# A change to a kernel

A Trainium2 kernel in raw Bass. Each change is traced through the code before it is run; then its result is given, and at the end why.

## The inputs

From the reference program:

~~~python
kernel_name = 'mk_xattn_ffn_d2_seqx_r4_efc2e9'
~~~

The reference program's inputs, by name, type and shape:

~~~text
x: float32 [2, 512, 1024]
ctx_4096: float32 [2, 1024, 1024]
L0_xattn_x1_scale: float32 [1]
L0_xattn_x1_zp: float32 [1]
L0_xattn_x2_scale: float32 [1]
L0_xattn_x2_zp: float32 [1]
L0_ffn_W_res: float32 [16, 1024]
L0_ffn_W_pre: float32 [4, 1024]
L0_ffn_W_post: float32 [4, 1024]
L0_ffn_H_res_base: float32 [4, 4]
L0_ffn_H_pre_base: float32 [4]
L0_ffn_H_post_base: float32 [4]
L0_ffn_gate: float32 [1]
L0_ffn_W_branch: float32 [256, 256]
L1_xattn_Wq: float32 [1024, 1024]
L1_xattn_bq: float32 [1024]
L1_xattn_Wk: float32 [1024, 1024]
L1_xattn_bk: float32 [1024]
L1_ffn_gate_w: float32 [2752, 1024]
L1_ffn_up_w: float32 [2752, 1024]
L1_ffn_down_w: float32 [1024, 2752]
L1_ffn_gate_a: float32 [16, 1024]
L1_ffn_gate_b: float32 [2752, 16]
L1_ffn_up_a: float32 [16, 1024]
L1_ffn_up_b: float32 [2752, 16]
L1_ffn_down_a: float32 [16, 2752]
L1_ffn_down_b: float32 [1024, 16]
~~~

## The kernel

This version passes the check below. Parts that the changes do not touch are left out, as marked.

~~~python
from contextlib import ExitStack
import concourse.bass as bass
from concourse import mybir
P = 128
B, S, D = 2, 512, 1024
T = B * S
POS = 1024
NT = T // P
BT = S // P
KD = D // P
KP = POS // P
NST, CST = 4, D // 4
NLOG = NST * NST + 2 * NST
SINK_ITERS, SINK_TAU = 50, 0.1
RMS_EPS, LN_EPS = 1.1920929e-07, 1e-05
HID, RANK = 2752, 16
HT = -(-HID // P)
HTAIL = HID - (HT - 1) * P
HALF = 512
QHALF = 128.0
MAGIC = 1.5 * 2.0 ** 23
WS = 64.0
# ... lines 23 to 27 left out
class Engine:
    def __init__(self, sem, fixed, rate, work):
        self.sem, self.count, self.items = sem, 0, []
        self.fixed, self.rate, self.work, self.clock = fixed, rate, work, 0.0
    def start(self, waits):
        return max([self.clock] + [finished[id(s), v] + 0.1 for s, v in waits])
    def do(self, ins, *waits, mark=True, work=None):
        self.items.append((waits, ins, (self.sem, 1) if mark else None))
        self.count += bool(mark)
        self.clock = self.start(waits) + self.fixed + self.rate * (self.work if work is None else work)
        finished[id(self.sem), self.count] = self.clock
        return self.sem, self.count
    def dma(self, slot, out, in_, *waits, work=1024):
        self.items.append((waits, lambda e: e.dma_start(out, in_), (slot.sem, 16)))
# ... lines 42 to 48 stand in the diff
        seen = {}
        for waits, ins, mark in self.items:
            for sem, value in waits:
                if seen.get(id(sem), 0) < value:
                    eng.wait_ge(sem, value)
                    seen[id(sem)] = value
            i = ins(eng)
            if mark:
                i.then_inc(*mark)
class Slot:
    busy = 0.0
    def __init__(self, sem):
        self.sem, self.count = sem, 0
class Ring:
    def __init__(self, bufs):
        self.free = [(buf, ()) for buf in bufs]
    def take(self):
        while not self.free:
            yield None
        return self.free.pop(0)
    def give(self, buf, *marks):
        self.free.append((buf, marks))
    def retire(self, *bufs):
        marks = []
        for buf in bufs:
            while buf not in [b for b, _ in self.free]:
                yield None
            n = [b for b, _ in self.free].index(buf)
            marks += self.free.pop(n)[1]
        return marks
def interleave(*tasks):
    ready = [[-lead, n, task, lead] for n, (task, lead) in enumerate(tasks)]
    asleep = []
    while ready:
        turn = min(ready, key=lambda t: (t[0], t[1]))
        try:
            mark = next(turn[2])
        except StopIteration:
            ready.remove(turn)
            mark = ()
# ... lines 89 to 99 left out
def build(nc, x, ctx, ctx_t, consts, small_w, w_branch, wq, wk, bqk, gate_w, gate_tail, up_w,
          up_tail, down_w, down_tail, gate_a, gate_bt, up_a, up_bt, down_a, down_bt, out_t):
    stack = ExitStack()
    with stack:
# ... lines 104 to 107 left out
        X = sb("X", [P, NT, D], F32)
        XT = sb("XT", [P, B, 2, KD, S], F16)
        POOL = sb("POOL", [P, 56 * 1024], F16)
        STG = sb("STG", [P, 3, D], F32)
        LORA = sb("LORA", [P, 2 * D + 2 * HID], F16)
        SM = sb("SM", [P, 320], F32)
        BST = sb("BST", [P, NT, 2, 6], F32)
        CST_ = sb("CST_", [P, NLOG + 5], F32)
# ... lines 116 to 120 left out
        H = region(0, 32).bitcast(F32).rearrange("p (g d) -> p g d", g=NT)
        Q1T = [region(16 * b + 8, 8).bitcast(BF16).rearrange("p (k t) -> p k t", k=KD) for b in range(B)]
        Q1 = [region(16 * b, 8).bitcast(BF16).rearrange("p (g d) -> p g d", g=BT) for b in range(B)]
        PT = [region(16 * b, 16).rearrange("p (s k t) -> p s k t", s=2, k=KD) for b in range(B)]
        Q2 = [region(32 + 16 * b, 16).bitcast(BF16).rearrange("p (k n) -> p k n", k=KP) for b in range(B)]
        M = region(32, 32).rearrange("p (k s n) -> p s k n", s=2, k=KD)
        CN = [region(at, 32).rearrange("p (s k n) -> p s k n", s=2, k=KP) for at in (32, 0)]
        H4 = region(32, 32).bitcast(F32).rearrange("p (g d) -> p g d", g=NT)
        WQ = region(64, 32).rearrange("p (s k n) -> p s k n", s=2, k=KD)
        WK = [region(96, 16).rearrange("p (k n) -> p k n", k=KD),
# ... lines 131 to 143 left out
        STAGE = [STG[:, i, :] for i in range(3)] + \
                [XT[:, 0, 0, 4 * i:4 * (i + 1), :].rearrange("p k t -> p (k t)").bitcast(F32) for i in range(2)]
        HTT = [XT[:, 0, 1, 4 * i:4 * (i + 1), :].rearrange("p k t -> p (k t)")
               .rearrange("p (s k t) -> p s k t", s=2, k=KD) for i in range(2)]
        SMALL = LORA[:, 0:7 * 1024].bitcast(F32)
        C2 = SMALL[:, 0:1024]
        XPT = SMALL[:, 1280:1536].bitcast(F16).rearrange("p (s k t) -> p s k t", s=2, k=2)
        WB = SMALL[:, 1536:2048].bitcast(F16).rearrange("p (s k c) -> p s k c", s=2, k=2)
        WSM = SMALL[:, 2048:2048 + KD * NLOG].bitcast(F16).rearrange("p (s k c) -> p s k c", s=2, k=KD)
# ... lines 153 to 155 left out
        LG = SMALL[:, 3072:3072 + NT * NLOG].rearrange("p (g c) -> p g c", g=NT)
# ... lines 157 to 162 left out
        PAIR = [stack.enter_context(nc.psum_tensor(f"PAIR{i}", [P, 2 * HALF], F32)) for i in range(4)]
# ... lines 164 to 166 left out
        MV = SM[:, 16:32].rearrange("p (g c) -> p g c", c=2)
        VE, SQ, RST, NMR, NT1, RN, CTX_, ROWX = (SM[:, 32 + 8 * i:40 + 8 * i] for i in range(8))
        BQ16 = SM[:, 96:112].bitcast(F16).rearrange("p (k c) -> p k c", k=KD)
        BQF = SM[:, 112:128].rearrange("p (v k) -> p v k", v=2)
# ... lines 171 to 175 left out
        PRE, POST = SM[:, 192:224], SM[:, 224:256]
        PX, RX, RX2, PR = (SM[:, 256 + 8 * i:264 + 8 * i] for i in range(4))
# ... lines 178 to 181 left out
        dve = Engine(sem("s_dve"), 0.07, 0.00104, 16)
        act = Engine(sem("s_act"), 0.2, 0.00083, D)
        pool = Engine(sem("s_pool"), 0.1, 0.00095, D)
        sp = Engine(sem("s_sp"), 0.0, 0.0, 0)
        pairs = Ring([0, 1, 2, 3])
        stg = Ring(range(5))
        stg_slot = [Slot(sem(f"s_stg{i}")) for i in range(5)]
        x_slot = [Slot(sem(f"s_x{g}")) for g in range(NT)]
        cst_slot, smw_slot, bqk_slot = Slot(sem("s_cst")), Slot(sem("s_smw")), Slot(sem("s_bqk"))
        out_slot = [Slot(sem(f"s_out{i}")) for i in range(2)]
        def mm3(dst, l_hi, l_lo, r_hi, r_lo, first, last, *waits, work=HALF):
            pe.do(lambda e: e.matmul(dst, l_hi, r_hi, start=first, stop=False), *waits, mark=False, work=work)
            pe.do(lambda e: e.matmul(dst, l_hi, r_lo, start=False, stop=False), mark=False, work=work)
            return pe.do(lambda e: e.matmul(dst, l_lo, r_hi, start=False, stop=last), mark=last, work=work)
        load_consts = sp.dma(cst_slot, CST_[:, :], consts)
# ... lines 197 to 206 left out
        s1, z1, s2, z2, gt = (CST_[:, NLOG + i:NLOG + i + 1] for i in range(5))
        V = dve.do
        V(lambda e: e.reciprocal(col(RQ1), s1), load_consts)
        V(lambda e: e.reciprocal(col(RQ2), s2))
        V(lambda e: e.tensor_scalar(col(ZD1), z1, -QHALF, None, ALU.add))
        V(lambda e: e.tensor_scalar(col(ZD2), z2, -QHALF, None, ALU.add))
# ... lines 213 to 218 left out
        def load(key, src, rows=P):
            s, free = yield from stg.take()
            arrived[key] = (s, STAGE[s][0:rows, :], sp.dma(stg_slot[s], STAGE[s][0:rows, :], src, *free))
            yield free[0] if free else load_consts
        def staged(key):
            while key not in arrived:
                yield None
            yield arrived[key][2]
            return arrived[key]
        def need(marks, key):
            while (key not in marks) if isinstance(marks, dict) else (len(marks) <= key):
# ... lines 230 to 244 stand in the diff
                yield from load(("wk", k), wk[k * P:(k + 1) * P, :])
        def rsqrt(dst, src, t1, w, mul=None):
            a = act.do(lambda e: e.activation(t1, src, ACT.Sqrt), w, work=8)
            yield a
            a = V(lambda e: e.reciprocal(dst, t1), a)
            yield a
            a = V(lambda e: e.tensor_tensor(t1, dst, dst, ALU.mult), a)
            yield a
            a = V(lambda e: e.tensor_tensor(t1, t1, src, ALU.mult), a)
            yield a
            a = V(lambda e: e.tensor_scalar(t1, t1, -0.5, 1.5, ALU.mult, ALU.add), a)
            yield a
            return V(lambda e: e.tensor_tensor(dst, dst, t1, ALU.mult), a)
        def layer_norm_terms(tiles, ready):
            for g in tiles:
                w = yield from need(ready, g)
                yield w
                for h in range(2):
                    a = V(lambda e, g=g, h=h: e.bn_stats(BST[:, g, h, :], X[:, g, h * HALF:(h + 1) * HALF]),
                          w, work=HALF)
                yield a
                a = V(lambda e, g=g: e.bn_aggr(MV[:, g, :], BST[:, g, :, :].rearrange("p h c -> p (h c)")), a)
                yield a
            g0, g1 = tiles[0], tiles[-1] + 1
            a = V(lambda e: e.tensor_scalar(VE[:, g0:g1], MV[:, g0:g1, 1], LN_EPS, None, ALU.add), a)
            yield a
            a = yield from rsqrt(RST[:, g0:g1], VE[:, g0:g1], NT1[:, g0:g1], a)
            yield a
            a = V(lambda e: e.scalar_tensor_tensor(NMR[:, g0:g1], MV[:, g0:g1, 0], -1.0, RST[:, g0:g1],
                                                   ALU.mult, ALU.mult), a)
            yield a
            return a
        def normalise(dst, g, *waits):
            return act.do(lambda e: e.activation(dst, X[:, g, :], ACT.Identity, bias=NMR[:, g:g + 1],
                                                 scale=RST[:, g:g + 1]), *waits)
        def quantise(tile, src, dst, scale, zero, *waits):
            a = act.do(lambda e: e.activation(tile, src, ACT.Relu, bias=zero, scale=scale), *waits)
            yield a
            a = V(lambda e: e.tensor_scalar(tile, tile, 255.0, MAGIC, ALU.min, ALU.add), a, work=HALF)
# ... lines 284 to 291 stand in the diff
                q2_done[b, k] = a
        def quant_tile(b, t, st):
            g = b * BT + t
            i, free = yield from stg.take()
            a = normalise(STAGE[i], g, st, *free)
            yield a
            a = yield from quantise(STAGE[i], STAGE[i], Q1[b][:, t, :], col(RQ1), z1, a, quant_consts)
            stg.give(i, a)
            yield a
            pr, free = yield from pairs.take()
            dst = PAIR[pr][:, 0:HALF].bitcast(BF16).rearrange("p (k t) -> p k t", k=KD)
            for k in range(KD):
                m = pe.do(lambda e, k=k: e.transpose(dst[:, k, :], Q1[b][:, t, k * P:(k + 1) * P],
                                                     IDB[:, :]), a, idb, *free, mark=(k == KD - 1), work=P)
            q1_pe[g] = m
            yield m
            a = act.do(lambda e: e.activation(Q1T[b][:, :, t * P:(t + 1) * P], dst, ACT.Copy), m)
            pairs.give(pr, a)
            q1t_done[g] = a
        def quant_x():
            for g in range(0, NT, 2):
# ... lines 313 to 320 stand in the diff
        c2_read = []
        def quant_product(b):
            pr, free = yield from pairs.take()
            for k in range(KP):
                q = yield from need(q2_done, (b, k))
                yield q
                for h in range(2):
                    a = pe.do(lambda e, h=h, k=k, pr=pr: e.matmul(
                        PAIR[pr][:, h * HALF:(h + 1) * HALF], ONES16[:, :],
                        Q2[b][:, k, h * HALF:(h + 1) * HALF], start=(k == 0), stop=(k == KP - 1)),
                        q, ones, *free, mark=(k == KP - 1))
            yield a
            c2 = V(lambda e, pr=pr: e.tensor_scalar(C2, PAIR[pr][:, :], col(ZD1), col(NS12),
                                                    ALU.mult, ALU.mult), a, quant_consts, *c2_read, work=D)
            pairs.give(pr, c2)
            for t in range(BT):
                yield (yield from need(q1t_done, b * BT + t))
            pr, free = yield from pairs.take()
            for t in range(BT):
                for k in range(KD):
                    a = pe.do(lambda e, t=t, k=k, pr=pr: e.matmul(
                        PAIR[pr][:, t:t + 1], Q1T[b][:, k, t * P:(t + 1) * P], ONES16[:, 0:1],
                        start=(k == 0), stop=(k == KD - 1)), q1t_done[b * BT + t], *free,
                        mark=(k == KD - 1), work=P)
# ... lines 345 to 348 left out
            pairs.give(pr, a)
            ctd = V(lambda e: e.tensor_scalar(ct, ct, col(KDD), None, ALU.add), a, c2)
            for t in range(BT):
                g = b * BT + t
                pr, free = yield from pairs.take()
                for k in range(KD):
                    for h in range(2):
                        a = pe.do(lambda e, t=t, k=k, h=h, pr=pr: e.matmul(
                            PAIR[pr][:, h * HALF:(h + 1) * HALF], Q1T[b][:, k, t * P:(t + 1) * P],
                            Q2[b][:, k, h * HALF:(h + 1) * HALF], start=(k == 0), stop=(k == KD - 1)),
                            *free, mark=(k == KD - 1 and h == 1))
                prod_pe[g] = a
                r = V(lambda e, g=g: e.scalar_tensor_tensor(X[:, g, :], C2, CTX_[:, g:g + 1], X[:, g, :],
                                                            ALU.add, ALU.add), ctd, work=D)
                c2_read[:] = [r]
                yield a
                r = V(lambda e, g=g, pr=pr: e.scalar_tensor_tensor(X[:, g, :], PAIR[pr][:, :], col(S12),
                                                                   X[:, g, :], ALU.mult, ALU.add), a, r, work=D)
                pairs.give(pr, r)
                x1[g] = r
        def transpose_tile(src, dst, w, free):
            pr, pfree = yield from pairs.take()
            for k in range(KD):
                a = pe.do(lambda e, k=k, pr=pr: e.transpose(
                    PAIR[pr][:, k * P:(k + 1) * P], src[:, k * P:(k + 1) * P], IDF[:, :]),
                    w, idf, *pfree, mark=(k == KD - 1), work=4 * P)
            yield a
            ps = PAIR[pr][:, :].rearrange("p (k t) -> p k t", k=KD)
            hi = act.do(lambda e: e.activation(dst[:, 0], ps, ACT.Copy), a, *free)
            yield hi
            lo = V(lambda e: e.tensor_tensor(dst[:, 1], ps, dst[:, 0], ALU.subtract), hi, work=D)
# ... lines 380 to 396 stand in the diff
                for n in range(KD):
                    for d in range(KD):
                        for first, last, wt in ((d == 0, False, wt_hi), (False, d == KD - 1, wt_lo)):
                            a = pe.do(lambda e, n=n, d=d, pr=pr, wt=wt, base=base, c0_=c0_, first=first,
# ... lines 401 to 407 stand in the diff
            for psv, dst in ((vp, VV), (up, UF)):
                s = V(lambda e, psv=psv, dst=dst: e.tensor_copy(dst, psv[:, :, 0]), a)
                yield s
                s = V(lambda e, psv=psv, dst=dst: e.tensor_tensor(dst, psv[:, :, 1], dst, ALU.add), s)
                yield s
            pairs.give(pr, s)
            s = V(lambda e: e.tensor_scalar(VV, VV, 1.0 / WS / 32.0, None, ALU.mult), s)
            s = V(lambda e: e.tensor_copy(U16[:, :, 0], UF), s)
            yield s
            bias[0] = V(lambda e: e.tensor_tensor(U16[:, :, 1], UF, U16[:, :, 0], ALU.subtract), s)
        def m_product():
            for xt in range(KD):
                if xt == 2:
                    yield from bias_products()
# ... lines 422 to 435 stand in the diff
                hi = act.do(lambda e, xt=xt, pr=pr: e.activation(M[:, 0, xt, :], PAIR[pr][:, :], ACT.Copy,
                                                                 scale=1.0 / WS / WS), a, q2_free)
                yield hi
                lo = V(lambda e, xt=xt, pr=pr: e.scalar_tensor_tensor(
                    M[:, 1, xt, :], PAIR[pr][:, :], 1.0 / WS / WS, M[:, 0, xt, :], ALU.mult,
                    ALU.subtract), hi, work=D)
                pairs.give(pr, lo)
                m_lo[xt] = lo
        sp.dma(smw_slot, SMF, small_w)
        smw = sp.dma(smw_slot, WBF, w_branch)
        bqk_in = sp.dma(bqk_slot, BQF, bqk)
        small = {}
        def small_weights():
            yield smw
            a = act.do(lambda e: e.activation(WSM[:, 0, :, :], SMF, ACT.Copy, scale=WS), smw, work=NLOG * KD)
            small["wsm"] = V(lambda e: e.scalar_tensor_tensor(
                WSM[:, 1, :, :].rearrange("p k c -> p (k c)"), SMF.rearrange("p k c -> p (k c)"), WS,
                WSM[:, 0, :, :].rearrange("p k c -> p (k c)"), ALU.mult, ALU.subtract), a, work=NLOG * KD)
            a = act.do(lambda e: e.activation(WB[:, 0, :, :], WBF, ACT.Copy, scale=WS), smw, work=HALF)
            yield a
            small["wb"] = V(lambda e: e.scalar_tensor_tensor(WB[:, 1, :, :], WBF, WS, WB[:, 0, :, :],
                                                             ALU.mult, ALU.subtract), a, work=HALF)
            dg_free[:] = [small["wb"]]
        for v in range(2):
            a = V(lambda e, v=v: e.tensor_copy(BQ16[:, :, 2 * v], BQF[:, v, :]), bqk_in)
            bq_done = V(lambda e, v=v: e.tensor_tensor(BQ16[:, :, 2 * v + 1], BQF[:, v, :],
                                                       BQ16[:, :, 2 * v], ALU.subtract), a)
        a = V(lambda e: e.tensor_tensor(PX, BQF[:, 0, :], BQF[:, 1, :], ALU.mult), bqk_in)
        px = V(lambda e: e.tensor_reduce(col(TMP), PX, AX.X, ALU.add), a)
        a = act.do(lambda e: e.activation(col(GATE), gt, ACT.Exp, scale=-1.0), load_consts, work=1)
        a = V(lambda e: e.tensor_scalar(col(GATE), col(GATE), 1.0, None, ALU.add), a)
        a = V(lambda e: e.reciprocal(col(GATE), col(GATE)), a)
        V(lambda e: e.tensor_scalar(col(OMG), col(GATE), -1.0, 1.0, ALU.mult, ALU.add), a)
        gate = V(lambda e: e.tensor_scalar(col(GSC), col(GATE), 1.0 / SINK_SCALE, None, ALU.mult), a)
        a = pe.do(lambda e: e.matmul(PAIR[0][:, 0:1], ONESF[:, :], col(TMP), start=True, stop=True), px, ones)
        c0 = V(lambda e: e.tensor_copy(col(C0), PAIR[0][:, 0:1]), a)
# ... lines 472 to 509 stand in the diff
            g0, g1 = b * BT, (b + 1) * BT
            n16 = BT * NST
            zp, ze = ZP[:, b * NE:(b + 1) * NE], ZE[:, b * NE:(b + 1) * NE]
            rs, rr = RS[:, b * n16:(b + 1) * n16], RR[:, b * n16:(b + 1) * n16]
            zp4 = zp.rearrange("p (i g j) -> p i g j", i=NST, g=BT)
            for i in range(NST):
                s = V(lambda e, i=i: e.tensor_scalar(zp4[:, i, :, :], LG[:, g0:g1, NST * i:NST * (i + 1)],
# ... lines 517 to 525 left out
            s = V(lambda e: e.tensor_reduce(rs, red(zp), AX.X, ALU.max), s, work=NE)
            yield s
            s = V(lambda e: e.tensor_tensor(flat(zp), flat(zp), bcast(rs), ALU.subtract), s, work=NE)
# ... lines 529 to 531 left out
            s = V(lambda e: e.tensor_reduce(rs, red(ze), AX.X, ALU.add), s, work=NE)
# ... lines 533 to 535 left out
            s = V(lambda e: e.tensor_tensor(flat(zp), flat(zp), bcast(rr), ALU.subtract), s, work=NE)
            yield s
            red, bcast, flat = column
            s = V(lambda e: e.tensor_reduce(rs, red(zp), AX.X, ALU.max), s, work=NE)
            yield s
            s = V(lambda e: e.tensor_tensor(flat(zp), flat(zp), bcast(rs), ALU.subtract), s, work=NE)
            yield s
            s = act.do(lambda e: e.activation(ze, zp, ACT.Exp, scale=0.5), s, work=NE)
# ... lines 544 to 563 left out
        def stream_weights(b):
            lg = yield from need(lg_done, b)
            g0, g1 = b * BT, (b + 1) * BT
            n16 = BT * NST
            px_, rx_ = PX[:, g0:g1], PR[:, g0:g1]
            for n, dst in enumerate((PRE, POST)):
                dst = dst[:, b * n16:(b + 1) * n16]
                d3 = dst.rearrange("p (g c) -> p g c", c=NST)
                src = LG[:, g0:g1, NST * NST + NST * n:NST * NST + NST * (n + 1)]
                bc = [P, BT, NST]
                s = V(lambda e, src=src: e.tensor_reduce(px_, src, AX.X, ALU.max), lg, px)
                yield s
                s = V(lambda e, src=src, d3=d3: e.tensor_tensor(d3, src, px_.unsqueeze(2).to_broadcast(bc),
                                                                ALU.subtract), s)
                yield s
                s = act.do(lambda e, dst=dst: e.activation(dst, dst, ACT.Exp), s, work=n16)
                yield s
                s = V(lambda e, d3=d3: e.tensor_reduce(px_, d3, AX.X, ALU.add), s)
                yield s
                s = V(lambda e: e.reciprocal(rx_, px_), s)
                yield s
                s = V(lambda e, d3=d3: e.tensor_tensor(d3, d3, rx_.unsqueeze(2).to_broadcast(bc), ALU.mult), s)
                yield s
            soft[b] = V(lambda e: e.tensor_scalar(POST[:, b * n16:(b + 1) * n16], POST[:, b * n16:(b + 1) * n16],
                                                  1.0 / WS, None, ALU.mult), s)
        dg_free, xpt_free, x2, y_pe = [], [], {}, {}
        def branch_product(b):
            sw = yield from need(soft, b)
            for t in range(BT):
                g = b * BT + t
                def h(n, g=g):
                    return H[:, g, n * CST:(n + 1) * CST]
                for n in range(NST):
                    a = act.do(lambda e, g=g, n=n: e.activation(DG[:, n, :], IDF[:, :], ACT.Copy,
                                                                scale=PRE[:, NST * g + n:NST * g + n + 1]),
                               sw, idf, *dg_free, work=P)
                yield a
                pr, free = yield from pairs.take()
                for k in range(2):
                    for n in range(NST):
                        a = pe.do(lambda e, k=k, n=n, pr=pr, h=h: e.matmul(
                            PAIR[pr][:, k * P:(k + 1) * P], h(n)[:, k * P:(k + 1) * P], DG[:, n, :],
                            start=(n == 0), stop=(n == NST - 1)), a, h_done[g], *free, mark=(n == NST - 1),
                            work=4 * P)
                dg_free[:] = [a]
                yield a
                xp = PAIR[pr][:, 0:2 * P].rearrange("p (k t) -> p k t", k=2)
                hi = act.do(lambda e, xp=xp: e.activation(XPT[:, 0, :, :], xp, ACT.Copy), a, *xpt_free, work=2 * P)
                yield hi
                lo = V(lambda e, xp=xp: e.tensor_tensor(XPT[:, 1, :, :], xp, XPT[:, 0, :, :],
                                                        ALU.subtract), hi, work=2 * P)
                yield lo
                for k in range(2):
                    a = mm3(PAIR[pr][:, HALF:HALF + CST], XPT[:, 0, k, :], XPT[:, 1, k, :], WB[:, 0, k, :],
                            WB[:, 1, k, :], k == 0, k == 1, lo, small["wb"], work=CST)
                xpt_free[:] = [a]
                y_pe[g] = (a, pr)
                yield a
# ... lines 622 to 647 left out
        def third_norm(b):
            m_done = yield from need(m_pe, KD - 1)
            gone = [m_done]
# ... lines 651 to 654 left out
            for g in range(b * BT, (b + 1) * BT):
                st = yield from layer_norm_terms([g], x2)
# ... lines 657 to 662 left out
        def project(b):
# ... lines 664 to 668 left out
            for t in range(BT):
                ts = slice(t * P, (t + 1) * P)
                for k in range(KD):
# ... lines 672 to 674 left out
                    a = pe.do(lambda e, t=t, k=k, ts=ts, pr=pr: e.matmul(
                        PAIR[pr][:, 2 * t:2 * t + 2], XT[:, b, 1, k, ts], U16[:, k, :],
                        start=False, stop=(k == KD - 1)), mark=(k == KD - 1), work=P)
# ... lines 678 to 680 left out
            s = V(lambda e: e.tensor_tensor(cb, cp[:, :, 1], cb, ALU.add), s)
            pairs.give(pr, s)
            s = V(lambda e: e.tensor_scalar(cb, cb, 1.0 / WS, col(C0), ALU.mult, ALU.add), s, c0)
            ctk[b] = V(lambda e: e.tensor_scalar(cb, cb, 1.0 / 32.0, None, ALU.mult), s)
            for n in range(0, KD, 2):
                pr, free = yield from pairs.take()
                for m in (n, n + 1):
                    dst = PAIR[pr][:, (m - n) * HALF:(m - n + 1) * HALF]
                    for k in range(KD):
                        ms = slice(m * P, (m + 1) * P)
                        a = mm3(dst, M[:, 0, k, ms], M[:, 1, k, ms], XT[:, b, 0, k, :], XT[:, b, 1, k, :],
# ... lines 692 to 694 left out
                for m in (n, n + 1):
                    ps = PAIR[pr][:, (m - n) * HALF:(m - n + 1) * HALF]
                    f = act.do(lambda e, m=m, ps=ps: e.activation(ps, ps, ACT.Identity, scale=1.0 / 32.0,
                                                                  bias=VV[:, m:m + 1]), a, work=HALF)
                    hi = act.do(lambda e, m=m, ps=ps: e.activation(PT[b][:, 0, m, :], ps, ACT.Copy), f,
                                tr3[b], work=HALF)
                    lo = V(lambda e, m=m, ps=ps: e.tensor_tensor(PT[b][:, 1, m, :], ps, PT[b][:, 0, m, :],
                                                                 ALU.subtract), hi, work=HALF)
                pairs.give(pr, lo)
                pt_pe[b], pt_done[b] = a, lo
            done[f"project {b}"] = a
        done = {}
        ct_done, cn_done, e_done, rsum, at_done, at_pe, av_pe, x3 = ({} for _ in range(8))
        def attention_loads():
            for what, b, room in (("ct", 0, "M"), ("ct", 1, "scores 0"), ("cn", 0, "project 1"),
                                  ("cn", 1, "scores 1")):
                if room == "M":
                    free = yield from need(m_pe, KD - 1)
                    while not retired:
# ... lines 714 to 727 stand in the diff
                                room_made[what, b])
                    yield hi
                    lo = V(lambda e, t=t, dst=dst, k=k: e.tensor_tensor(dst[:, 1, k, :], t, dst[:, 0, k, :],
                                                                        ALU.subtract), hi, work=D)
                    stg.give(i, lo)
                    (ct_done if what == "ct" else cn_done)[b, k] = lo
        def scores(b):
            for t in range(BT):
                g = b * BT + t
                ts = slice(t * P, (t + 1) * P)
                pr, free = yield from pairs.take()
                for k in range(KD):
# ... lines 740 to 742 left out
                    for h in range(2):
                        cs = slice(h * HALF, (h + 1) * HALF)
                        a = mm3(PAIR[pr][:, cs], PT[b][:, 0, k, ts], PT[b][:, 1, k, ts], CT[:, 0, k, cs],
                                CT[:, 1, k, cs], k == 0, k == KD - 1, pt_done[b], c, *free)
                    yield (pe.sem, pe.count)
                tasks_e.append(weights(b, t, pr, a))
            done[f"scores {b}"] = a
        tasks_e = []
        def weights(b, t, pr, a):
            g = b * BT + t
            s = V(lambda e: e.tensor_reduce(MXS[:, g:g + 1], PAIR[pr][:, :], AX.X, ALU.max), a, work=D)
            s = V(lambda e: e.tensor_tensor(MXS[:, g:g + 1], MXS[:, g:g + 1], CTK[:, g:g + 1],
                                            ALU.add), s, ctk[b])
            s = V(lambda e: e.tensor_tensor(BIA[:, g:g + 1], CTK[:, g:g + 1], MXS[:, g:g + 1],
                                            ALU.subtract), s)
# ... lines 758 to 760 left out
            pairs.give(pr, s)
# ... lines 762 to 764 left out
        def spread():
            for g in range(NT):
                b, t = g // BT, g % BT
                e = yield from need(e_done, g)
                yield e
                gone = m_pe[KD - 1] if b == 0 else (yield from need(av_pe, t))
                at_pe[g], at_done[g] = yield from transpose_tile(
                    Y[b][:, t, :], AT[:, :, :, t * P:(t + 1) * P], e, [gone])
        def attend(b):
            for t in range(BT):
# ... lines 775 to 779 left out
                for k in range(KP):
# ... lines 781 to 783 left out
                    for h in range(2):
                        cs = slice(h * HALF, (h + 1) * HALF)
# ... lines 786 to 801 left out
        def fourth_norm():
            for g in range(NT):
                b, t = g // BT, g % BT
                st = yield from layer_norm_terms([g], x3)
# ... lines 806 to 811 left out
        GRP = 3
        lf = {}
        def load_factor(name, dst, src, which, scale, free):
            width = src.shape[1]
            for n0 in range(0, width, D):
                n1 = min(n0 + D, width)
                s, sfree = yield from stg.take()
                st = STAGE[s][0:GRP * 32, 0:n1 - n0]
                z = pool.do(lambda e, st=st: e.memset(st, 0.0), *sfree)
                yield z
                for q in range(GRP):
                    got = sp.dma(stg_slot[s], STAGE[s][32 * q:32 * q + RANK, 0:n1 - n0], src[:, n0:n1], z,
                                 work=RANK)
                yield got
                hi = V(lambda e, st=st, n0=n0, n1=n1: e.tensor_scalar(
# ... lines 827 to 829 left out
                lo = V(lambda e, s=s, n0=n0, n1=n1, lw=lw: e.scalar_tensor_tensor(
# ... lines 831 to 834 left out
        def load_factors():
            while "cn" not in [key[0] for key in arrived]:
                yield None
            gone = yield from need(x2, NT - 1)
# ... lines 839 to 842 left out
        def prep_chunks(src, dst, fa, fb, nk, width, kp, dst_free, factor_done, fa_cols, fb_cols):
            s, free = yield from stg.take()
            st = STAGE[s][0:kp, 0:nk * width].rearrange("p (k c) -> p k c", k=nk)
            got = sp.dma(stg_slot[s], st, src, *free)
# ... lines 847 to 858 left out
            hi = act.do(lambda e, st=st: e.activation(dst[0:kp, 0, :, :], st, ACT.Copy), w, *dst_free,
                        work=nk * width)
            yield hi
            lo = V(lambda e, st=st: e.tensor_tensor(dst[0:kp, 1, :, :], st, dst[0:kp, 0, :, :],
# ... lines 863 to 913 left out
        def hidden():
            for n in range(2 * HT):
                j, up = n // 2, n % 2
                width = P if j < HT - 1 else HTAIL
                _, pr, a = yield from need(products, n)
                yield a
                if up:
# ... lines 921 to 924 left out
                    hi = act.do(lambda e, up_ps=up_ps, j=j, width=width: e.activation(
                        HIDT[0:width, j, 0, :], up_ps, ACT.Copy), r)
                    yield hi
                    lo = V(lambda e, up_ps=up_ps, j=j, width=width: e.tensor_tensor(
# ... lines 929 to 939 left out
        def prepare_down():
            gone = yield from need(done, "folds 0")
# ... lines 942 to 961 left out
        def residual_transposed():
            gu_pe = yield from need(slab_pe, 2 * HT - 1)
            for m in range(KD):
                if m:
                    yield (yield from need(down_pe, m - 1))
                pr, free = yield from pairs.take()
                for g in range(NT):
                    a = pe.do(lambda e, g=g, m=m, pr=pr: e.transpose(
                        PAIR[pr][:, g * P:(g + 1) * P], X[:, g, m * P:(m + 1) * P], IDF[:, :]),
                        *free, mark=(g == NT - 1), work=4 * P)
                yield a
                r = act.do(lambda e, m=m, pr=pr: e.activation(XT3[:, m, :], PAIR[pr][:, :], ACT.Copy), a, gu_pe)
                pairs.give(pr, r)
                xt3_done[m] = r
        def down():
            for m in range(KD):
                pr, free = yield from pairs.take()
                sl = (m + 1) % 2
                for k in range(HT):
# ... lines 981 to 983 left out
                    for b in range(B):
                        bs = slice(b * S, (b + 1) * S)
                        a = mm3(PAIR[pr][:, b * HALF:(b + 1) * HALF], DWN[sl][0:kp, 0, k, :],
# ... lines 987 to 990 left out
                results.append((pr, a))
        results = []
        def store():
            for m in range(KD):
                pr, a = yield from need(results, m)
                xt3 = yield from need(xt3_done, m)
                yield a
                for h in range(2):
                    hs = slice(h * HALF, (h + 1) * HALF)
                    r = V(lambda e, m=m, pr=pr, hs=hs: e.scalar_tensor_tensor(
                        XT3[:, m, hs], PAIR[pr][:, hs], 1.0 / (HS * WS), XT3[:, m, hs], ALU.mult, ALU.add),
                        a, xt3, work=HALF)
                    stored.append(sp.dma(out_slot[0], out_t[m * P:(m + 1) * P, hs], XT3[:, m, hs], r, work=HALF))
# ... lines 1004 to 1018 stand in the diff
        block = stack.enter_context(nc.Block())
        @block.sync
        def _(eng):
            sp.run(eng)
            eng.wait_ge(*stored[-1])
        @block.gpsimd
        def _(eng):
            pool.run(eng)
        @block.scalar
        def _(eng):
            act.run(eng)
        @block.vector
        def _(eng):
            dve.run(eng)
        @block.tensor
        def _(eng):
            pe.run(eng)
def kernel(**inputs):
# ... lines 1037 to 1040 left out
    x, ctx = a["x"].reshape(T, D), a["ctx_4096"]
# ... lines 1042 to 1044 left out
    small = np.concatenate([a["L0_ffn_W_res"], a["L0_ffn_W_pre"], a["L0_ffn_W_post"]])
# ... lines 1046 to 1074 left out
~~~

## The check

Each version is built for the chip and then run in the instruction-level simulator with its race detector on. The run must end, and the outputs must be finite and agree with the reference within bounds. A version can fail by a data race, a semaphore race, a deadlock, NaN or inf, wrong values, a read of memory that it has not written, or a refusal by the build. The simulator fills memory that was never written with NaN and refuses most reads of bytes that still belong to an earlier tile.

## Change 1, to the kernel above

~~~diff
--- before.py
+++ after.py
@@ -42,7 +42,7 @@
         slot.count += 16
         begin = self.start(waits)
         self.clock = begin + 0.05
-        Slot.busy = max(Slot.busy, begin) + work * 0.0021
+        Slot.busy = max(Slot.busy, begin) + work * 0.0016
         finished[id(slot.sem), slot.count] = Slot.busy + 2.0
         return slot.sem, slot.count
     def run(self, eng):
@@ -230,15 +230,13 @@
                 yield None
             return marks[key]
         x_in = {}
+        for g in range(BT):
+            x_in[g] = sp.dma(x_slot[g], X[:, g, :], x[g * P:(g + 1) * P, :])
         def early_loads():
-            for g in range(BT):
-                x_in[g] = sp.dma(x_slot[g], X[:, g, :], x[g * P:(g + 1) * P, :])
-            yield x_in[0]
             for k in range(KP):
                 yield from load(("q", 0, k), ctx[0, k * P:(k + 1) * P, :])
-                if k % 2:
-                    g = BT + k // 2
-                    x_in[g] = sp.dma(x_slot[g], X[:, g, :], x[g * P:(g + 1) * P, :])
+            for g in range(BT, NT):
+                x_in[g] = sp.dma(x_slot[g], X[:, g, :], x[g * P:(g + 1) * P, :])
             for k in range(KP):
                 yield from load(("q", 1, k), ctx[1, k * P:(k + 1) * P, :])
                 yield from load(("wq", k), wq[k * P:(k + 1) * P, :])
@@ -284,8 +282,8 @@
             yield a
             return pool.do(lambda e: e.tensor_scalar(dst, tile, 1.0, -(MAGIC + QHALF), ALU.mult, ALU.add), a)
         q2_done, q1_pe, q1t_done, prod_pe, x1 = {}, {}, {}, {}, {}
-        def quant_context(b):
-            for k in range(KP):
+        def quant_context(b, odd):
+            for k in range(odd, KP, 2):
                 i, t, got = yield from staged(("q", b, k))
                 a = yield from quantise(t, t, Q2[b][:, k, :], col(RQ2), z2, got, quant_consts)
                 stg.give(i, a)
@@ -313,8 +311,8 @@
                 st = yield from layer_norm_terms([g, g + 1], x_in)
                 for n in (g, g + 1):
                     quant_tiles.append(quant_tile(n // BT, n % BT, st))
-        def in_turn(tasks, total):
-            for n in range(total):
+        def in_turn(tasks, total, first=0, step=1):
+            for n in range(first, total, step):
                 task = yield from need(tasks, n)
                 yield from task
         quant_tiles = []
@@ -380,17 +378,16 @@
             pairs.give(pr, lo)
             return a, lo
         w_done, m_pe, m_lo, bias = {}, {}, {}, {}
-        def split_weights():
+        def split_weights(name, hi_of, lo_of):
             for d in range(KD):
-                for name, hi_t, lo_t in (("wq", WQ[:, 0, d, :], WQ[:, 1, d, :]),
-                                         ("wk", WK[0][:, d, :], WK[1][:, d, :])):
-                    i, t, got = yield from staged((name, d))
-                    hi = act.do(lambda e, t=t, hi_t=hi_t: e.activation(hi_t, t, ACT.Copy, scale=WS), got)
-                    yield hi
-                    lo = V(lambda e, t=t, lo_t=lo_t, hi_t=hi_t: e.scalar_tensor_tensor(
-                        lo_t, t, WS, hi_t, ALU.mult, ALU.subtract), hi, work=D)
-                    stg.give(i, lo)
-                w_done[d] = lo
+                hi_t, lo_t = hi_of[:, d, :], lo_of[:, d, :]
+                i, t, got = yield from staged((name, d))
+                hi = act.do(lambda e, t=t, hi_t=hi_t: e.activation(hi_t, t, ACT.Copy, scale=WS), got)
+                yield hi
+                lo = V(lambda e, t=t, lo_t=lo_t, hi_t=hi_t: e.scalar_tensor_tensor(
+                    lo_t, t, WS, hi_t, ALU.mult, ALU.subtract), hi, work=D)
+                stg.give(i, lo)
+                w_done[name, d] = lo
         def bias_products():
             pr, free = yield from pairs.take()
             for base, wt_hi, wt_lo, c0_ in ((0, WK[0], WK[1], 0), (HALF, WQ[:, 0], WQ[:, 1], 2)):
@@ -401,7 +398,7 @@
                                       last=last: e.matmul(
                                 PAIR[pr][:, base + 2 * n:base + 2 * n + 2], wt[:, d, n * P:(n + 1) * P],
                                 BQ16[:, d, c0_:c0_ + 2], start=first, stop=last),
-                                w_done[KD - 1], bq_done, *free, mark=last, work=P)
+                                w_done["wq", KD - 1], w_done["wk", KD - 1], bq_done, *free, mark=last, work=P)
                     yield a
             vp = PAIR[pr][:, 0:2 * KD].rearrange("p (k c) -> p k c", c=2)
             up = PAIR[pr][:, HALF:HALF + 2 * KD].rearrange("p (k c) -> p k c", c=2)
@@ -422,14 +419,14 @@
                 q2_free = yield from need(prod_pe, BT - 1 if xt < BT else NT - 1)
                 pr, free = yield from pairs.take()
                 for d in range(KD):
-                    w = yield from need(w_done, d)
+                    w = [(yield from need(w_done, ("wq", d))), (yield from need(w_done, ("wk", d)))]
                     if xt == 0:
-                        yield w
+                        yield w[1]
                     for h in range(2):
                         cs = slice(h * HALF, (h + 1) * HALF)
                         xs = slice(xt * P, (xt + 1) * P)
                         a = mm3(PAIR[pr][:, cs], WQ[:, 0, d, xs], WQ[:, 1, d, xs], WK[0][:, d, cs],
-                                WK[1][:, d, cs], d == 0, d == KD - 1, w, *free)
+                                WK[1][:, d, cs], d == 0, d == KD - 1, *w, *free)
                     yield (pe.sem, pe.count)
                 m_pe[xt] = a
                 yield a
@@ -472,38 +469,44 @@
         pairs.free[0] = (0, (c0,))
         h_done, lg_done, soft, hres = {}, {}, {}, {}
         htt = Ring([0, 1])
-        def second_norm(b):
-            lpr, lfree = yield from pairs.take()
+        second_tiles = []
+        def second_norm():
+            for g in range(0, NT, 2):
+                st = yield from layer_norm_terms([g, g + 1], x1)
+                for n in (g, g + 1):
+                    second_tiles.append(second_tile(n, st))
+        def second_tile(g, st):
+            b, t = g // BT, g % BT
+            gone = q1_pe[b * BT + BT - 1] if t < 2 else (yield from need(prod_pe, b * BT + BT - 1))
+            h_done[g] = normalise(H[:, g, :], g, st, gone)
+            yield h_done[g]
+            i, free = yield from htt.take()
+            _, split = yield from transpose_tile(H[:, g, :], HTT[i], h_done[g], free)
+            yield split
+            pr, pfree = yield from pairs.take()
+            for k in range(KD):
+                a = mm3(PAIR[pr][:, 0:NLOG], HTT[i][:, 0, k, :], HTT[i][:, 1, k, :], WSM[:, 0, k, :],
+                        WSM[:, 1, k, :], k == 0, k == KD - 1, split, small["wsm"], *pfree, work=P)
+            htt.give(i, a)
+            yield a
+            a = V(lambda e: e.tensor_copy(LG[:, g, :], PAIR[pr][:, 0:NLOG]), a)
+            pairs.give(pr, a)
+            raw[g] = a
+        raw = {}
+        def logits(b):
             for t in range(BT):
-                g = b * BT + t
-                if t % 2 == 0:
-                    st = yield from layer_norm_terms([g, g + 1], x1)
-                gone = q1_pe[b * BT + BT - 1] if t < 2 else (yield from need(prod_pe, b * BT + BT - 1))
-                h_done[g] = normalise(H[:, g, :], g, st, gone)
-                yield h_done[g]
-                i, free = yield from htt.take()
-                _, split = yield from transpose_tile(H[:, g, :], HTT[i], h_done[g], free)
-                yield split
-                for k in range(KD):
-                    a = mm3(PAIR[lpr][:, t * NLOG:(t + 1) * NLOG], HTT[i][:, 0, k, :], HTT[i][:, 1, k, :],
-                            WSM[:, 0, k, :], WSM[:, 1, k, :], k == 0, k == KD - 1, split, small["wsm"],
-                            *lfree, work=P)
-                htt.give(i, a)
-            g0, g1 = b * BT, (b + 1) * BT
-            s = V(lambda e: e.tensor_tensor(RN[:, g0:g1], RST[:, g0:g1], RST[:, g0:g1], ALU.mult), st)
-            s = V(lambda e: e.tensor_tensor(RN[:, g0:g1], RN[:, g0:g1], MV[:, g0:g1, 1], ALU.mult), s)
-            s = V(lambda e: e.tensor_scalar(RX[:, g0:g1], RN[:, g0:g1], RMS_EPS, None, ALU.add), s)
-            s = yield from rsqrt(RN[:, g0:g1], RX[:, g0:g1], RX2[:, g0:g1], s)
-            s = V(lambda e: e.tensor_scalar(RN[:, g0:g1], RN[:, g0:g1], 1.0 / WS, None, ALU.mult), s)
-            yield a
-            for t in range(BT):
-                g = g0 + t
-                r = V(lambda e, t=t, g=g: e.scalar_tensor_tensor(
-                    LG[:, g, :], PAIR[lpr][:, t * NLOG:(t + 1) * NLOG], RN[:, g:g + 1], CST_[:, 0:NLOG],
-                    ALU.mult, ALU.add), s, a)
-            pairs.give(lpr, r)
+                a = yield from need(raw, b * BT + t)
+            gs = slice(b * BT, (b + 1) * BT)
+            s = V(lambda e: e.tensor_tensor(RN[:, gs], RST[:, gs], RST[:, gs], ALU.mult), a)
+            s = V(lambda e: e.tensor_tensor(RN[:, gs], RN[:, gs], MV[:, gs, 1], ALU.mult), s)
+            s = V(lambda e: e.tensor_scalar(RX[:, gs], RN[:, gs], RMS_EPS, None, ALU.add), s)
+            s = yield from rsqrt(RN[:, gs], RX[:, gs], RX2[:, gs], s)
+            s = V(lambda e: e.tensor_scalar(RN[:, gs], RN[:, gs], 1.0 / WS, None, ALU.mult), s)
+            yield s
+            for g in range(b * BT, (b + 1) * BT):
+                r = V(lambda e, g=g: e.scalar_tensor_tensor(
+                    LG[:, g, :], LG[:, g, :], RN[:, g:g + 1], CST_[:, 0:NLOG], ALU.mult, ALU.add), s)
             lg_done[b] = r
-            yield r
         NE = BT * NST * NST
         def mixing_weights(b):
             lg = yield from need(lg_done, b)
@@ -714,14 +717,14 @@
                         yield None
                 else:
                     free = yield from need(done, room)
+                room_made[what, b] = free
                 for k in range(KD):
                     src = (ctx_t if what == "ct" else ctx)[b, k * P:(k + 1) * P, :]
                     yield from load((what, b, k), src)
-                    room_made[what, b] = free
         room_made = {}
-        def attention_splits():
+        def attention_splits(odd):
             for what, b in (("ct", 0), ("ct", 1), ("cn", 0), ("cn", 1)):
-                for k in range(KD):
+                for k in range(odd, KD, 2):
                     dst = CT if what == "ct" else CN[b]
                     i, t, got = yield from staged((what, b, k))
                     hi = act.do(lambda e, t=t, dst=dst, k=k: e.activation(dst[:, 0, k, :], t, ACT.Copy), got,
@@ -1004,15 +1007,21 @@
                 pairs.give(pr, r)
         stored = []
         interleave(
-            (early_loads(), 4.0), (quant_x(), 1.0), (in_turn(quant_tiles, NT), 1.0), (small_weights(), 0.0),
-            (quant_context(0), 0.0), (quant_context(1), 0.0), (split_weights(), 0.0),
-            (quant_product(0), 1.0), (quant_product(1), 1.0), (in_turn([second_norm(0), second_norm(1)], 2), 1.0), (m_product(), -0.5),
-            (mixing_weights(0), 3.0), (mixing_weights(1), 0.0), (stream_weights(0), 0.0),
-            (stream_weights(1), 0.0), (branch_product(0), 0.0), (branch_product(1), 0.0),
+            (early_loads(), 4.0), (quant_x(), 1.0),
+            (in_turn(quant_tiles, NT, 0, 2), 1.0), (in_turn(quant_tiles, NT, 1, 2), 1.0),
+            (quant_context(0, 0), 0.0), (quant_context(0, 1), 0.0), (small_weights(), 0.0),
+            (quant_context(1, 0), 0.0), (quant_context(1, 1), 0.0),
+            (split_weights("wq", WQ[:, 0], WQ[:, 1]), 0.0), (split_weights("wk", WK[0], WK[1]), 0.0),
+            (quant_product(0), 1.0), (quant_product(1), 0.5), (second_norm(), 2.0),
+            (in_turn(second_tiles, NT, 0, 2), 2.0), (in_turn(second_tiles, NT, 1, 2), 2.0),
+            (logits(0), 3.0), (logits(1), 2.0), (m_product(), -0.5),
+            (mixing_weights(0), 3.0), (mixing_weights(1), 2.0), (stream_weights(0), 0.0),
+            (stream_weights(1), 0.0), (branch_product(0), 0.0), (branch_product(1), -1.0),
             (mix(0), 1.0), (mix(1), 0.0), (third_norm(0), 2.0), (third_norm(1), 0.0),
             (in_turn([project(0), scores(0), project(1), scores(1), attend(0), attend(1), gate_up(), down()],
                      8), 0.0),
-            (attention_loads(), 2.0), (attention_splits(), 0.0), (in_turn(tasks_e, NT), 1.0), (spread(), 0.0),
+            (attention_loads(), 2.0), (attention_splits(0), 0.0), (attention_splits(1), 0.0),
+            (in_turn(tasks_e, NT), 1.0), (spread(), 0.0),
             (attended(), 1.0), (fourth_norm(), 0.0), (load_factors(), 0.0), (prepare_slabs(0), 0.0),
             (prepare_slabs(1), 0.0), (hidden(), 1.0), (prepare_down(), 0.0), (residual_transposed(), 0.0),
             (store(), 0.0))
~~~

### Trace

1. Hunks in diff order.
 - `Slot.busy`: modelled DMA rate only, `0.0021` to `0.0016`; no buffer.
 - `early_loads`: x tiles 0..3 issued at once outside the task, tiles 4..7 after the eight `("q",0,k)` loads; touches `X`, `x_slot`, `stg`.
 - `quant_context(b, odd)`: k split by parity; `Q2`, `stg`.
 - `in_turn`: gains `first, step`.
 - `split_weights(name, hi_of, lo_of)`: one task per weight; `w_done` keyed by `(name, d)`.
 - `bias_products`, `m_product`: two waits in place of one.
 - `second_norm` becomes `second_norm`, `second_tile`, `logits`; touches `H`, `HTT`, PSUM pairs, `LG`, `RN`, `RX`, `RX2`.
 - `room_made` set before the loads; `attention_splits(odd)`.
 - `interleave`: new task list and leads.

2. Can the new issue order deadlock on the chip? Each instruction's waits are marks returned by earlier `do` or `dma` calls, so a wait only names something already emitted. The cost model change can move the order but not make a cycle. What remains is a build in which all tasks starve for a `Ring` buffer; that is looked at in steps 8 and 9.

3. x loads. Each `x_in[g]` is the sole DMA on `x_slot[g]`, value 16, so the Trainium skill's warning about two transfers in flight sharing one DMA semaphore does not bite. `layer_norm_terms` does `need(ready, g)`, and a dict lookup sleeps until key g exists, so tiles 4..7 arriving later only delay. `w` is passed to `bn_stats`. The tiles have separate `X[:, g, :]` ranges. Nothing is left unordered.

4. `quant_context`, b=0: odd=0 gives k=0,2,4,6; odd=1 gives 1,3,5,7. All eight `q2_done` keys are still written. The consumer takes `need(q2_done, (b, k))` for every k and waits `q`, so pool order across the two tasks does not matter. The later product matmuls on `Q2` carry only `*free`, but they follow, on the in-order PE queue, the ones-matmuls that waited on every k. Same queue, already gated.

5. C2 is shared by both batches. Could `quant_product(1)` overwrite it before `quant_product(0)` has emitted its reads? `c2_read` only protects reads already emitted. C2(1) needs `q2_done[1,7]`; that load stands behind 4 x tiles, 8 contexts, 4 x tiles and 21 interleaved loads, near 38 × 1.64 ≈ 62 modelled µs. C2(0) needs twelve transfers, about 22 µs, then four products of 16 matmuls, about 14 µs, with x tiles 0..3 now loaded first. The margin is some 20 µs, though it is a margin of scheduling and not a stated dependency; the scheduler's lines 89 to 99 are left out. Not a finding, but the softest place so far.

6. Two streams of quant tiles: tile 3's transposes may be emitted before tile 2's, so `q1_pe[3]` no longer covers tile 2. H[1] (4 KiB) lies over Q1 tiles 2 and 3, and `second_tile` uses `gone = q1_pe[b * BT + BT - 1]` for t<2. Is tile 2's read of Q1 covered? `normalise(H..., st, gone)` also waits `st`, which follows `x1[0]` and `x1[1]`. `x1` waits the product `a`, and before that `quant_product` demands `q1t_done` for all four tiles, with matmuls waiting on each. The product lies after every transpose on PE, where matmuls complete in program order as the skill's TensorE page says. So `st` covers it. H[2], H[3] over Q1T wait `prod_pe[3]`, emitted after all four products.

7. Weights. `w_done["wq", d]` and `["wk", d]` are DVE `lo` marks, and each `lo` waits its `hi` on ACT. `m_product` passes both with `*w`, so hi and lo of both operands are ready. At xt=2 `bias_products` reads `w_done["wq", 7]` and `["wk", 7]`; xt=0 already needed d=7 of both, so neither lookup fails. The writes go to disjoint slices `hi_of[:, d, :]`. `t` and the slices are bound as lambda defaults. `stg.give(i, lo)` frees after the ACT read too.

8. `second_tile`. Lambdas use `g` and `pr`, locals of one generator each assigned once (the inner `pr` of `transpose_tile` is another scope). Pair take: `transpose_tile` gives its pair back, then a fresh pair is taken with `*pfree`; eight k-steps of `mm3` write columns 0:24, start only at k=0, mark at k=7. The copy waits `a`, then `pairs.give(pr, a)`. A tile never holds two pairs, whereas the old code held `lpr` over four tiles; the pressure falls. Copy is PSUM to SBUF on VectorE, F32, legal. `small["wsm"]` must exist: its DMA is issued before the tasks run, and a second tile needs `x1`, far later.
 HTT has two slots and at most two tile tasks hold them; `htt.give(i, a)` follows the PE reads, and both the ACT `hi` writes wait `free`, with `lo` after `hi`.

9. Could `third_norm` withdraw HTT before tiles 6 and 7 take one? Lines 651 to 654 are left out. The visible gate is `m_pe[7]`, and xt=4..7 each need `prod_pe[7]`, then 4×48 matmuls at about 0.22 µs, over 40 µs, at lead -0.5 against the tiles' 2.0. Second tiles therefore go first in the visible ordering. No failure is shown.

10. `logits(b)`. It collects four `raw` marks but waits only the last, `raw[b*4+3]`. Parity streams can emit `raw[2]` after `raw[3]`; is LG[2] read too early? The first `s` reads only RST and the second reads MV; their writers precede `raw[3]` through `st`. The `r` ops wait the final `s`, a DVE mark emitted after all four `raw` copies existed. Waiting on that higher count of `s_dve`, incremented only by the strict FIFO queue, includes `raw[2]`. LG is read and written in place elementwise, same tile. RN, RX, RX2 columns are per b, so the two logits tasks are disjoint. Later overwriting of MV and RST by `third_norm` needs `x2`, downstream of `lg_done`. The formula is unchanged: raw × RN + consts.

11. `layer_norm_terms` for the second norm on pairs overwrites NMR, RST of g, g+1; the first normalise of both precedes `x1[g+1]`. Ordered.

12. Attention. `room_made[what, b] = free` now precedes the first load, so a splitter waking on `arrived` finds the key. Parity covers k=0..7 between the two tasks; `hi` waits `room_made`, `lo` waits `hi`, and the done key is per (b, k). `ct` 1 loads start only after `need(done, "scores 0")`. The consumer lines 740 to 742 and 781 to 783 are left out.

13. Weighing. No visible line leaves an access unordered, no name is missing, and operands are legal. The riskiest new access is `second_tile`'s write of H[1] over Q1 with tiles issued out of order, closed by `yield (yield from need(q1t_done, b * BT + t))` ahead of the products that `st` depends on. Residual risk lies in the C2 emission order and the HTT withdrawal. The forecast is that the version passes.

Verdict before the run: it passes the check (chance of passing: 77 in 100).

### Result

The version failed with a data race.

~~~text
RaceCondition: Single-core race (core 0)
READ(LORA) without proper synchronization with prior op WRITE(LORA) which is Activation instruction #118, but this READ is only synchronized with Activation instructions through #117.
Prior Instruction I-708 : ACT Activation wait:S[s_dve]>=593 out=[dt.float32@LORA_set+2560:[[3776, 128], [1, 128]]] in=[dt.float32@IDF_set:[[128, 128], [1, 128]], 0, dt.float32@SM_set+208:[[320, 128], [1, 1]], 0] func=ActivationFunctionType.Copy  update:S[s_act]++1
Current Instruction I-5431 :  PE Matmult wait:S[s_dve]>=633 out=[dt.float32@PAIR1_set:[[1024, 128], [1, 128]]] in=[dt.float32@LORA_set+2560:[[3776, 128], [1, 128]], dt.float32@POOL_set+3072:[[28672, 128], [1, 128]]] start_tensor_calc=True stop_tensor_calc=False tile_size=(128, 128) tile_position=(0, 0) 
~~~

## Why change 1 failed

Another version passed the same check. Against the failing version:

~~~diff
--- before.py
+++ after.py
@@ -1012,11 +1012,11 @@
             (quant_context(0, 0), 0.0), (quant_context(0, 1), 0.0), (small_weights(), 0.0),
             (quant_context(1, 0), 0.0), (quant_context(1, 1), 0.0),
             (split_weights("wq", WQ[:, 0], WQ[:, 1]), 0.0), (split_weights("wk", WK[0], WK[1]), 0.0),
-            (quant_product(0), 1.0), (quant_product(1), 0.5), (second_norm(), 2.0),
+            (in_turn([quant_product(0), quant_product(1)], 2), 1.0), (second_norm(), 2.0),
             (in_turn(second_tiles, NT, 0, 2), 2.0), (in_turn(second_tiles, NT, 1, 2), 2.0),
             (logits(0), 3.0), (logits(1), 2.0), (m_product(), -0.5),
             (mixing_weights(0), 3.0), (mixing_weights(1), 2.0), (stream_weights(0), 0.0),
-            (stream_weights(1), 0.0), (branch_product(0), 0.0), (branch_product(1), -1.0),
+            (stream_weights(1), 0.0), (in_turn([branch_product(0), branch_product(1)], 2), 0.0),
             (mix(0), 1.0), (mix(1), 0.0), (third_norm(0), 2.0), (third_norm(1), 0.0),
             (in_turn([project(0), scores(0), project(1), scores(1), attend(0), attend(1), gate_up(), down()],
                      8), 0.0),
~~~

`DG` is one buffer for both batches. The message's offsets identify the parties. The ACT scale `SM_set+208` is `PRE` column 16, so that write is n=0 of tile 4, batch 1. The PE operand `POOL_set+3072` is `H[:, 3, ...]`, batch 0.

`branch_product(0)` emitted tile 3's four `DG` writes, then paused at `yield a` or in `pairs.take()`. `branch_product(1)`, a separate task, then emitted tile 4's writes with `*dg_free`. That list still held tile 2's matmul, because `dg_free[:] = [a]` runs only after tile 3's matmuls are emitted. Tile 3's matmul, emitted after them, waits for its own `DG` writes, for `h_done[3]` and for its pair, and by the message none of these reaches past ACT #117. Write #118 and that read are ordered in neither direction.

The change let batch 1's stream weights finish early enough to overlap. In the repair, `in_turn([branch_product(0), branch_product(1)], 2)` starts batch 1 only after batch 0 has emitted everything, so `dg_free` always names the last reader. That is a cure.

The rule is the Trainium skill's "Architecture — The Big Picture": engines are ordered only by semaphores. A chip could multiply tile 3 by tile 4's weights.

The trace in hindsight. No step visited `branch_product`. Step 1 noted leads for the task list, and step 13 then claimed "No visible line leaves an access unordered". The printed code showed one `DG` without a batch index, one shared `dg_free`, and two yield points between writing `DG` and updating that list. `XPT` with `xpt_free` has the same form.

In the first kernel both branch tasks also stood separately. There `in_turn([second_norm(0), second_norm(1)], 2)` delayed batch 1's logits, so timing protected them, not a wait.

Step 5 found this very pattern in `C2` and `c2_read`, then closed it with modelled microseconds, although it admitted the margin was "not a stated dependency". Its counts of 12 and 38 transfers also leave out four small loads (`consts`, `small_w`, `w_branch`, `bqk`) that are issued ahead of the tasks and that the model charges at the same default `work=1024`. With them the counts are at least 16 and 42. The gap of 26 transfers stays, but it proves no order. The message does not report `C2`. The passing version puts the two quant products in turn as well.

To carry over. When a change alters the leads or readiness of generator tasks that share one buffer and one free-mark list, look for a yield between the buffer's write and the update of that list. A margin in modelled time does not close the gap; an emission order or a wait does.
